# A change to a kernel

A Trainium2 kernel in raw Bass. Each change is traced through the code before it is run; then its result is given, and at the end why.

## The inputs

From the reference program:

~~~python
kernel_name = 'mk_xattn_ffn_d2_seqx_r4_04dcb5'
~~~

The reference program's inputs, by name, type and shape:

~~~text
x: float32 [1, 2048, 256]
ctx_768: float32 [1, 1601, 192]
L0_xattn_Wq: float32 [256, 512]
L0_xattn_Wk: float32 [192, 512]
L0_xattn_Wv: float32 [192, 512]
L0_xattn_Wo: float32 [512, 256]
L0_xattn_bo: float32 [256]
L0_ffn_W_exp: float32 [256, 1024]
L0_ffn_b_exp: float32 [1024]
L0_ffn_up_weights: float32 [10, 512, 2, 2]
L0_ffn_up_bias: float32 [1024]
L0_ffn_down_weights: float32 [10, 512, 2, 2]
L0_ffn_W_con: float32 [1024, 256]
L0_ffn_b_con: float32 [256]
L0_ffn_down_bias: float32 [256]
L1_xattn_Wq: float32 [256, 512]
L1_xattn_Wk: float32 [192, 512]
L1_xattn_Wv: float32 [192, 512]
L1_xattn_Wout: float32 [512, 256]
L1_xattn_bout: float32 [256]
L1_ffn_wqkv: float32 [2, 256, 1536]
L1_ffn_q_scale: float32 [2, 64]
L1_ffn_k_scale: float32 [2, 64]
L1_ffn_wo: float32 [2, 512, 256]
L1_ffn_ln_g: float32 [2, 256]
L1_ffn_ln_b: float32 [2, 256]
L1_ffn_w1: float32 [2, 256, 1364]
L1_ffn_b1: float32 [2, 1364]
L1_ffn_w2: float32 [2, 682, 256]
L1_ffn_b2: float32 [2, 256]
~~~

## The kernel

This version passes the check below. Parts that the changes do not touch are left out, as marked.

~~~python
import numpy as np
import concourse.bass as bass
from concourse import mybir
from contextlib import ExitStack
F32 = mybir.dt.float32
F32R = mybir.dt.float32r
BF16 = mybir.dt.bfloat16
ALU = mybir.AluOpType
ACT = mybir.ActivationFunctionType
AX = mybir.AxisListType
P = 128
NQ = 2048
D = 256
DT = D // P
NC_ = 1601
DC = 192
HEADS, DH = 8, 64
INNER = HEADS * DH
PAIRS = HEADS // 2
CH = 512
NCH = NQ // CH
LATE = NCH - 1
KT = -(-NC_ // P)
# ... lines 24 to 26 left out
HT0 = HID0 // P
# ... lines 28 to 38 left out
class Scope:
    def __init__(self, nc, tag):
        self.nc, self.tag, self.stack, self.sems = nc, tag, ExitStack(), []
# ... lines 42 to 48 left out
    def sb(self, name, shape, dt=F32):
        return self.stack.enter_context(self.nc.sbuf_tensor(f"{self.tag}_{name}", shape, dt))
    def over(self, name, at, shape, dt):
        return self.nc.alloc_sbuf_tensor_at(f"{self.tag}_{name}", shape, dt, offset=at)
    def ps(self, name, shape, dt=F32):
        return self.stack.enter_context(self.nc.psum_tensor(f"{self.tag}_{name}", shape, dt))
    def sem(self, name):
        self.sems.append(self.nc.alloc_semaphore(f"{self.tag}_{name}"))
        return self.sems[-1]
    def block(self):
        return self.stack.enter_context(self.nc.Block())
class Norm:
    def __init__(self, s, src, dst, ones_mean, eps, banks, source_ready=None):
        self.src, self.dst, self.ones_mean, self.eps, self.banks = src, dst, ones_mean, eps, banks
        self.source_ready = source_ready
        self.sq = s.sb("sq", [P, 2, DT, CH])
        self.std = s.sb("std", [P, 2, CH])
        self.rstd = s.sb("rstd", [P, 2, CH])
        self.mean_ps = s.ps("mean", [P, banks, CH])
        self.var_ps = s.ps("var", [P, banks, CH])
        self.mean_done = s.sem("mean_done")
        self.centred = s.sem("centred")
        self.squared = s.sem("squared")
        self.var_done = s.sem("var_done")
        self.std_done = s.sem("std_done")
        self.rstd_done = s.sem("rstd_done")
        self.normed = s.sem("normed")
# ... lines 76 to 82 stand in the diff
            pe.wait_ge(self.centred, c - self.banks + 1)
        for k in range(DT):
            last = pe.matmul(self.mean_ps[:, c % self.banks, :], self.ones_mean[:, :], self.src[:, k, self.chunk(c)],
                             start=k == 0, stop=k == DT - 1)
        last.then_inc(self.mean_done, 1)
    def variance(self, pe, c):
        pe.wait_ge(self.squared, c + 1)
        if c >= self.banks:
            pe.wait_ge(self.std_done, c - self.banks + 1)
        for k in range(DT):
            last = pe.matmul(self.var_ps[:, c % self.banks, :], self.ones_mean[:, :], self.sq[:, c % 2, k, :],
                             start=k == 0, stop=k == DT - 1)
        last.then_inc(self.var_done, 1)
    def centre(self, dve, c):
        dve.wait_ge(self.mean_done, c + 1)
        b = c % self.banks
        dve.tensor_tensor(self.dst[:, :, self.chunk(c)], self.src[:, :, self.chunk(c)],
                          self.mean_ps[:, b:b + 1, :].broadcast_to([P, DT, CH]), ALU.subtract).then_inc(self.centred, 1)
    def square(self, act, c):
        act.wait_ge(self.centred, c + 1)
        if c >= 2:
            act.wait_ge(self.var_done, c - 1)
        act.activation(self.sq[:, c % 2, :, :], self.dst[:, :, self.chunk(c)], ACT.Square).then_inc(self.squared, 1)
    def root(self, act, c):
        act.wait_ge(self.var_done, c + 1)
        if c >= 2:
            act.wait_ge(self.rstd_done, c - 1)
        act.activation(self.std[:, c % 2, :], self.var_ps[:, c % self.banks, :], ACT.Sqrt,
                       bias=self.eps[:, 0:1]).then_inc(self.std_done, 1)
    def invert(self, dve, c):
        dve.wait_ge(self.std_done, c + 1)
        if c >= 2:
            dve.wait_ge(self.normed, c - 1)
        dve.reciprocal(self.rstd[:, c % 2, :], self.std[:, c % 2, :]).then_inc(self.rstd_done, 1)
    def scale(self, pool, c):
        pool.wait_ge(self.rstd_done, c + 1)
        pool.wait_ge(self.squared, c + 1)
        part = self.dst[:, :, self.chunk(c)]
# ... lines 121 to 125 left out
def load_attention_weights(eng, done, w, wv_sb, wq, wk, wv):
    for dst, src in ((w[:, :, 0, :], wk), (wv_sb, wv)):
        eng.dma_start(dst[:, 0, :], src[0:P, :]).then_inc(done, 16)
        for h in range(2):
            eng.dma_start(dst[h * DH:(h + 1) * DH, 1, :], src[P:DC, :]).then_inc(done, 16)
# ... lines 131 to 142 left out
class Fold:
    def __init__(self, s):
        self.exp_u = s.sb("exp_u", [P, HT0, WD])
        self.within_t = s.sb("within_t", [P, HT0, P])
# ... lines 147 to 153 stand in the diff
    up_w, down_w = a["L0_ffn_up_weights"], a["L0_ffn_down_weights"]
    TX = NQ // P
    with Scope(nc, "load") as s:
# ... lines 157 to 170 left out
        c_in, w_in, exp_in, bias_in, hot_in, pairs_in, last_in, kept_in = [
            s.sem(n) for n in ("c_in", "w_in", "exp_in", "bias_in", "hot_in", "pairs_in", "last_in", "kept_in")]
# ... lines 173 to 182 left out
        norm = Norm(s, resid, hn, ones_mean, eps, 1, (taken, lambda c: DT * (c + 1)))
# ... lines 184 to 189 left out
        def _(sp):
            slow = dict(allow_slow_non_contiguous=True)
# ... lines 192 to 202 left out
                sp.dma_start(last_pairs[:, d, :, :], w[SPREAD].rearrange("k i j -> k (i j)").unsqueeze(0).broadcast_to([P, HT0 * P // 2, 4])).then_inc(last_in, 16)
            load_attention_weights(sp, w_in, *weights)
# ... lines 205 to 215 stand in the diff
                pool.wait_ge(norm.normed, d + 2)
# ... lines 217 to 221 left out
                for j in range(2):
                    rows = slice(j * P // 2, (j + 1) * P // 2)
                    pool.tensor_tensor(out[rows], factors[rows, :, :, :, j], before[rows], ALU.mult).then_inc(whole, 1)
                    pool.wait_ge(whole, 2 * d + j + 1)
            pool.memset(ident[:, :], 0.0).then_inc(ident_zero, 1)
            pool.memset(ones_mean[:, :], 1.0 / D).then_inc(consts, 1)
            pool.memset(ones64[:, :], 1.0).then_inc(consts, 1)
            pool.memset(eps[:, :], EPS).then_inc(consts, 1)
# ... lines 230 to 238 left out
        def _(pe):
            def turn(n):
                src, k, rows, tiles = groups[n]
# ... lines 242 to 339 left out
        def _(dve):
# ... lines 341 to 356 left out
            for n, (src, k, rows, tiles) in enumerate(groups):
# ... lines 358 to 360 left out
                dve.tensor_copy(dst[0:rows, k, t0:t0 + toks],
                                tp[0:rows, n % 4, :, :].rearrange("p j q -> p (j q)")[:, 0:toks]).then_inc(taken, 1)
# ... lines 363 to 374 left out
CHUNKS = PAIRS * NCH
STEPS = CHUNKS * KT
# ... lines 377 to 386 left out
DIVIDE_AT = 12
# ... lines 388 to 394 stand in the diff
    maxima = lambda g: [("max", g, qt, j) for j in range(4) for qt in range(4)]
    def group(g):
        p, u = divmod(g - 1, NCH)
        keys = units(p + 1, u) if p + 1 < PAIRS else []
# ... lines 399 to 414 left out
    norm = lambda kind: [(kind, 0, 0, 0)]
# ... lines 416 to 443 left out
    for n in range(STEPS + 2):
# ... lines 445 to 461 left out
        if g and g < CHUNKS:
            if t == SUMS_AFTER:
                out.append(("sums", g - 1, 0, 0))
            if t == DIVIDE_AT:
                out.append(("divide", g - 1, 0, 0))
    queries = [op for op in out if op[0] == "project" and op[2] >= 4 and op[1] * NCH + op[2] - 4 > 1]
    for op in queries:
# ... lines 469 to 473 left out
        if out[at - 1][0] == "invert":
# ... lines 475 to 482 stand in the diff
        k_hi = [s.sb(f"k_hi{b}", [P, KEYW], F32R) for b in range(2)]
# ... lines 484 to 498 left out
        st = s.ps("st", [P, 2, 2, CH])
        av = s.ps("av", [P, CH])
        ring = s.ps("ring", [P, RINGS, CH])
        consts_set = s.sem("consts_set")
        v_made, v_copied = s.sem("v_made"), s.sem("v_copied")
        ring_full, ring_read, sums_copied = s.sem("ring_full"), s.sem("ring_read"), s.sem("sums_copied")
        cast, k_copied, kd_made, kd_halved, kd_done = s.sem("cast"), s.sem("k_copied"), s.sem("kd_made"), s.sem("kd_halved"), s.sem("kd_done")
        topped, turned, shift_in = s.sem("topped"), s.sem("turned"), s.sem("shift_in")
        scored, exped, weighed, summed = s.sem("scored"), s.sem("exped"), s.sem("weighed"), s.sem("summed")
# ... lines 508 to 514 stand in the diff
        late = slice(LATE * CH, NQ)
# ... lines 516 to 519 left out
        units = {op[1:]: n for n, op in enumerate(op for op in order if op[0] == "project")}
# ... lines 521 to 548 left out
        def k_block(u):
# ... lines 550 to 558 stand in the diff
                    sp.wait_ge(ring_read, reads_at[op])
                    for h in range(2):
                        sp.dma_start(shift[h * DH:h * DH + 1, g % 2, :].bitcast(F32).rearrange("a (t q) -> a t q", q=P),
                                     negmax_t[4 * h:4 * h + 4, g % 2, :].bitcast(F32)).then_inc(shift_in, 16)
                if kind == "divide":
# ... lines 564 to 575 stand in the diff
        def _(pool):
            pool.memset(shift[:, :, :].bitcast(F32), 0.0).then_inc(consts_set, 1)
            pool.memset(ones_r[:, :].bitcast(F32), 1.0).then_inc(consts_set, 1)
            for op in order:
                kind, n, u, _ = op
                if kind == "scores":
                    g, t = divmod(n, KT)
                    if t == 0 or n >= STEPS - KT + LAST_ADDED:
                        continue
                    rows = key_rows(t)
                    pool.wait_ge(exped, n + 1)
                    if t == 1:
                        if g == 0:
                            pool.wait_ge(var_done, 1)
                        if g >= 2:
                            pool.wait_ge(ring_full, slots[("sums", g - 2, 0, 0)] + 1)
# ... lines 592 to 595 left out
                    pool.tensor_tensor(psum_p[0:rows, g % 2, :, :], probs[0:rows, n % PBUFS, :, :], a[0:rows],
                                       ALU.add).then_inc(summed, 1)
                if kind == "scale":
                    pool.wait_ge(rstd_done, 4)
                    pool.wait_ge(squared, 1)
                    part = hn[:, :, late]
                    pool.tensor_tensor(part, part, std.broadcast_to([P, DT, CH]), ALU.mult).then_inc(normed, 1)
# ... lines 603 to 608 left out
                if kind == "divide":
# ... lines 610 to 614 left out
                    if g >= 2:
                        pool.wait_ge(o_stored[g % 2], 16 * (g // 2))
                    pool.tensor_tensor(o_sb[:, g % 2, :], av_sb[:, g % 2, :], s_sb[:, g % 2, :], ALU.mult).then_inc(outed, 1)
        @block.scalar
        def _(act):
            for op in order:
                kind, p, u, t = op
                if kind == "project":
                    r = slots[op]
                    act.wait_ge(ring_full, r + 1)
                    if u < 4:
# ... lines 626 to 630 left out
                        act.activation(k_hi[p % 2][:, k_block(u)], ring[:, r % RINGS, 0:m], ACT.Copy).then_inc(cast, 1)
# ... lines 632 to 671 left out
        def _(dve):
            for op in order:
                kind, p, u, t = op
                if kind == "split":
                    r = slots[("project", p, u, 0)]
                    bank = ring[:, r % RINGS, :]
                    dve.wait_ge(cast, units[(p, u, 0)] + 1)
# ... lines 679 to 723 left out
                if kind == "centre":
                    dve.wait_ge(mean_done, 1)
                    dve.tensor_tensor(hn[:, :, late], resid[:, :, late], av[:, :].unsqueeze(1).broadcast_to([P, DT, CH]),
                                      ALU.subtract).then_inc(centred, 1)
                if kind == "recip":
# ... lines 729 to 734 stand in the diff
                    part = s_sb[:, g % 2, i * P:(i + 1) * P]
# ... lines 736 to 742 stand in the diff
                    pe.wait_ge(*slot_reads[r - RINGS])
            for op in order:
                kind, p, u, t = op
                r = slots.get(op)
                if kind in ("mean", "variance"):
                    if kind == "variance":
                        pe.wait_ge(squared, 1)
                    for k in range(DT):
                        rows = resid[:, k, late] if kind == "mean" else psum_p[:, 0, k, :]
                        last = pe.matmul(av[:, :], ones_mean[:, :], rows, start=k == 0, stop=k == DT - 1)
                    last.then_inc(mean_done if kind == "mean" else var_done, 1)
# ... lines 754 to 783 left out
                if kind == "max":
# ... lines 785 to 787 left out
                    if needed > in_place:
                        in_place = needed
                        pe.wait_ge(cast, needed)
# ... lines 791 to 795 left out
                if kind == "turn":
# ... lines 797 to 802 stand in the diff
                    pair = g // NCH
                    b = pair % 2
                    rows, keys = key_rows(kt), slice(kt * P, kt * P + key_rows(kt))
# ... lines 806 to 811 left out
                    if n >= 2:
                        pe.wait_ge(exped, n - 1)
                    terms = [(kd_hi[b], q_hi[g % QBUFS]), (kd_lo[b], q_hi[g % QBUFS]), (kd_hi[b], q_lo[g % QBUFS])]
                    for i, (a, x) in enumerate(terms):
                        for h in range(2):
# ... lines 817 to 822 stand in the diff
                            last = pe.matmul(st[0:rows, n % 2, h, :], ones_r[halves[h], :], shift[halves[h], g % 2, :],
                                             start=False, stop=True, skip_group_check=True)
                    last.then_inc(scored, 1)
                if kind == "values":
                    n = p
                    g, kt = divmod(n, KT)
                    rows, pair = key_rows(kt), g // NCH
                    pe.wait_ge(exped, n + 1)
# ... lines 831 to 839 left out
                if kind == "tilesum":
                    r = slots[("sums", CHUNKS - 1, 0, 0)]
                    rows = key_rows(p % KT)
# ... lines 843 to 845 left out
                    for h in range(2):
                        pe.matmul(ring[halves[h], r % RINGS, :], ones64[0:rows, :], probs[0:rows, p % PBUFS, h, :],
                                  start=begins, stop=False)
                if kind == "sums":
                    final = p == CHUNKS - 1
# ... lines 851 to 853 left out
                    for h in range(2):
                        last = pe.matmul(ring[halves[h], r % RINGS, :], ones64[:, :], psum_p[:, p % 2, h, :],
# ... lines 856 to 929 stand in the diff
                norm.square(act, c)
# ... lines 931 to 966 stand in the diff
        UPS = HT0 * (STAGES - WITHIN)
# ... lines 968 to 979 left out
        def factors(item):
# ... lines 981 to 983 left out
            own, other = (side, side), ((side, 1 - side) if d == 0 else (1 - side, side))
# ... lines 985 to 1003 stand in the diff
                    k, half = divmod(n, 2)
                    if n >= 2:
                        pe.wait_ge(act_freed, n - 1)
                    pe.wait_ge(combined, UPS if half else UPS - 4)
                    for j in range(4):
                        t = 4 * half + j
                        last = pe.transpose(ring[:, n % 2, j * P:(j + 1) * P], exp_t[:, t, k * P:(k + 1) * P], ident[:, :])
                    last.then_inc(ring_full, 1)
            def apply_down(n):
# ... lines 1013 to 1015 left out
                for j in range(2):
# ... lines 1017 to 1037 stand in the diff
                apply_down(n)
        @block.scalar
        def _(act):
            act.dma_start(con[0][:, :, :], a["L0_ffn_W_con"].rearrange("(t p) d -> p t d", p=P)).then_inc(con_in, 16)
            def keep(st, d, tiles=range(HT0)):
                for t in tiles:
                    item = (d, st, t)
                    m = number[item]
                    if m >= 4:
                        act.wait_ge(combined, m - 3)
                    if m == UPS:
                        act.wait_ge(con_in, 16)
                    if done_before(item):
                        act.wait_ge(combined, done_before(item))
                    wd = D if d else WD
                    act.activation(tmp[:, m % 4, 0:wd], source(item)[0][:, t, :], ACT.Copy, scale=factors(item)[0]).then_inc(kept, 1)
# ... lines 1054 to 1080 stand in the diff
        def _(dve):
            def combine(st, d, tiles=range(HT0)):
                for t in tiles:
                    item = (d, st, t)
                    m = number[item]
                    src, dst = source(item)
                    wd = D if d else WD
                    other = t ^ (1 << (st - WITHIN))
                    if m == UPS:
                        dve.wait_ge(con_in, 16)
                    dve.wait_ge(kept, m + 1)
                    if done_before(item):
                        dve.wait_ge(combined, done_before(item))
                    dve.scalar_tensor_tensor(dst[:, t, :], src[:, other, :], factors(item)[1], tmp[:, m % 4, 0:wd],
# ... lines 1095 to 1127 stand in the diff
            norm.scale_all(pool)
def butterfly_ffn_phase(nc, hn, w_up, b_up, w_down, b_out, resid, ones_mean, eps, *next_weights):
    STAGED = 4
    with Scope(nc, "ffn0") as s:
# ... lines 1132 to 1138 left out
        ps = s.ps("ps", [P, 2, CH])
        made = s.sem("made")
        gelued = s.sem("gelued")
        out_done = s.sem("out_done")
        added = s.sem("added")
# ... lines 1144 to 1146 left out
        norm = Norm(s, resid, hn, ones_mean, eps, 1, (added, lambda c: DT * (c + 1)))
# ... lines 1148 to 1154 left out
        def _(pe):
            def up(c):
                pe.wait_ge(x_split, c + 1)
                for j in range(HT0):
# ... lines 1159 to 1169 left out
                    last.then_inc(made, 1)
            def down(c):
                for m in range(DT):
# ... lines 1173 to 1175 left out
                    if n >= 2:
                        pe.wait_ge(added, n - 1)
# ... lines 1178 to 1193 left out
        def _(act):
            for n in range(NCH * HT0):
                c, j = divmod(n, HT0)
                act.wait_ge(made, n + 1)
                if n >= STAGED:
                    act.wait_ge(g_split, n - STAGED + 1)
                act.activation(gel[:, n % STAGED, :], hid[:, n % 4, :], ACT.Gelu, bias=b_up[:, j:j + 1]).then_inc(gelued, 1)
# ... lines 1201 to 1207 left out
        def _(dve):
            count = 0
            def split(dst, at, src, done):
                nonlocal count
                count += 1
                dve.tensor_copy(dst[0][at], src).then_inc(leading, 1)
                dve.wait_ge(leading, count)
                dve.tensor_tensor(dst[1][at], src, dst[0][at].bitcast(F32), ALU.subtract).then_inc(done, 1)
            def split_x(c):
                if c >= 2:
                    dve.wait_ge(made, (c - 1) * HT0)
                split(x, (slice(None), c % 2), hn[:, :, c * CH:(c + 1) * CH], x_split)
            def add(n):
                c, m = divmod(n, DT)
                dve.wait_ge(out_done, n + 1)
                part = resid[:, m, c * CH:(c + 1) * CH]
                dve.scalar_tensor_tensor(part, ps[:, m, :], b_out[:, m:m + 1], part, ALU.add, ALU.add).then_inc(added, 1)
# ... lines 1225 to 1228 left out
            for c in range(NCH + 1):
                if c + 1 < NCH:
                    split_x(c + 1)
                for j in range(HT0):
# ... lines 1233 to 1238 left out
                    if c == 0 and j in (3, 6):
                        half = (slice(None), slice(j // 6 * HT0 // 2, (j // 6 + 1) * HT0 // 2))
                        split(down_w, half, w_down[half], w_split)
# ... lines 1242 to 1251 stand in the diff
UNITS = 2 * PAIRS
# ... lines 1253 to 1274 left out
def layers_phase(nc, tag, a, wqkv, y, y_mid, resid, resid_at, resid_dram, cst, ident, ones_mean, eps):
    with Scope(nc, tag) as s:
        PB = 4
        wo = s.sb("wo", [P, PAIRS, D])
# ... lines 1279 to 1290 left out
        norm = sq[:, 0, :]
# ... lines 1292 to 1305 left out
        hn = s.over("hn", hn_at, [P, DT, CH], F32)
# ... lines 1307 to 1311 left out
        banks = s.ps("banks", [P, 4, CH])
# ... lines 1313 to 1316 left out
        sem = s.sem
# ... lines 1318 to 1322 left out
        exped, o_copied = sem("exped"), sem("o_copied")
# ... lines 1324 to 1354 left out
                sem, count = {"P": (squared, UNITS), "V": (v_copied, WPC), "B": (qk_done, UNITS)}[kind]
# ... lines 1356 to 1500 left out
            def mean(c, l):
                pe.wait_ge(mid_done, DT * (c + 1))
                back_free(pe, c, 0)
                for k in range(DT):
                    last = pe.matmul(back[:, 0, :], ones_mean[:, :], y_mid[:, k, toks(c, l, k)], start=k == 0, stop=k == DT - 1)
                last.then_inc(back_full, 1)
            def variance(c):
                pe.wait_ge(hsquared, c + 1)
                back_free(pe, c, 1)
                for k in range(DT):
                    last = pe.matmul(back[:, 1, :], ones_mean[:, :], gel[:, k, :], start=k == 0, stop=k == DT - 1)
                last.then_inc(back_full, 1)
# ... lines 1513 to 1826 left out
    for st in range(SPREAD):
# ... lines 1828 to 1830 left out
    def __init__(self, s, a, cst, y, y_mid, wqkv):
        self.a, self.cst, self.y, self.y_mid, self.wqkv = a, cst, y, y_mid, wqkv
        self.sel_t = s.sb("sel_t", [P, UNITS, P])
        self.loaded, self.sel_in, self.qkv_in, self.converted = [s.sem(n) for n in ("loaded", "sel_in", "qkv_in", "converted")]
        self.sel_done = s.sem("sel_done")
    def load(self, sp):
        sp.dma_start(self.sel_t[:, :, :], self.a["c_sel_t"]).then_inc(self.sel_in, 16)
        sp.dma_start(self.cst["low"][:, :], self.a["c_low"]).then_inc(self.loaded, 16)
        for i, n in enumerate(("mask", "mask_first")):
            sp.dma_start(self.cst[n][:, :], self.a["c_masks"][:, i, :]).then_inc(self.loaded, 16)
        sp.dma_start(self.cst["sel"][:, :, :], self.a["c_sel"]).then_inc(self.loaded, 16)
        sp.dma_start(self.wqkv[2][:, :, :], self.a["L1_ffn_wqkv"][0].rearrange("(k p) n -> p k n", p=P)).then_inc(self.qkv_in, 16)
        sp.dma_start(self.cst["table"][:, :, :], self.cst["tables"][:, :, 0:CH]).then_inc(self.loaded, 16)
        scales = self.cst["scales"]
        for l in range(LAYERS):
            for i, n in enumerate(("L1_ffn_q_scale", "L1_ffn_k_scale")):
                sv = self.a[n][l].rearrange("(p a) -> p a", a=1)
                for r in (0, DH):
                    sp.dma_start(scales[r:r + DH, l, i, 0:1], sv).then_inc(self.loaded, 16)
                    sp.dma_start(scales[r:r + DH // 2, l, i, 1:2], sv[DH // 2:DH]).then_inc(self.loaded, 16)
                    sp.dma_start(scales[r + DH // 2:r + DH, l, i, 1:2], sv[0:DH // 2]).then_inc(self.loaded, 16)
# ... lines 1852 to 1879 left out
def store_phase(nc, a, b, ident, out):
    TX = NQ // P
    with Scope(nc, "store") as s:
# ... lines 1883 to 1891 left out
        def _(pool):
            for c in range(NCH):
                part = slice(c * CH, (c + 1) * CH)
                pool.tensor_tensor(y[:, :, part], a[:, :, part], b[:, :, part], ALU.add).then_inc(summed, 1)
# ... lines 1896 to 1917 left out
def transformer_kernel(nc, a, out):
    with Scope(nc, "all") as s:
        ident = s.sb("ident", [P, P])
        ones_mean = s.sb("ones_mean", [P, P])
        ones64 = s.sb("ones64", [P, DH])
        eps = s.sb("eps", [P, 1])
        resid_at = -(-nc.sbuf_base // 32) * 32
        resid = s.sb("resid", [P, DT, NQ])
        o_dram = nc.dram_tensor("o_scratch", (INNER, NQ), F32, kind="Internal").ap()
        with Scope(nc, "ctx") as s1:
            ctx_t = s1.sb("ctx_t", [P, 2, NC_ + 1])
            hn = s1.sb("hn", [P, DT, NQ])
            with Scope(nc, "bf") as s2:
                w_up = s2.sb("w_up", [P, DT, HID0])
                w_down = s2.sb("w_down", [P, HT0, D])
                b_up = s2.sb("b_up", [P, HT0])
                b_out = s2.sb("b_out", [P, DT])
# ... lines 1935 to 1949 stand in the diff
        "L0_ffn_W_exp", "L0_ffn_b_exp", "L0_ffn_up_weights", "L0_ffn_up_bias", "L0_ffn_down_weights",
        "L0_ffn_W_con", "L0_ffn_b_con", "L0_ffn_down_bias",
        "L1_xattn_Wq", "L1_xattn_Wk", "L1_xattn_Wv", "L1_xattn_Wout", "L1_xattn_bout",
# ... lines 1953 to 1969 left out
~~~

## The check

Each version is built for the chip and then run in the instruction-level simulator with its race detector on. The run must end, and the outputs must be finite and agree with the reference within bounds. A version can fail by a data race, a semaphore race, a deadlock, NaN or inf, wrong values, a read of memory that it has not written, or a refusal by the build. The simulator fills memory that was never written with NaN and refuses most reads of bytes that still belong to an earlier tile.

## Change 1, to the kernel above

~~~diff
--- before.py
+++ after.py
@@ -76,7 +76,7 @@
     def chunk(self, c):
         return slice(c * CH, (c + 1) * CH)
     def mean(self, pe, c):
-        if self.source_ready:
+        if self.source_ready and self.source_ready[1](c) > 0:
             sem, count = self.source_ready
             pe.wait_ge(sem, count(c))
         if c >= self.banks:
@@ -147,7 +147,6 @@
         self.big = s.sb("big", [P, 2, (STAGES - WITHIN) * 4, 4])
         self.biases = s.sb("biases", [P, DT, 2])
         self.upb = s.sb("upb", [P, HT0])
-        self.o_bias = s.sb("o_bias", [P, DT])
 def load_phase(nc, a, ident, ones_mean, ones64, eps, resid, ctx_t, hn, fold, *weights):
     xv = a["x"].rearrange("b (t p) d -> p (b t) d", p=P)
     ctx = a["ctx_768"]
@@ -205,11 +204,10 @@
             for d, w in ((1, down_w), (0, up_w)):
                 sp.dma_start(fold.big[:, d, :, :], w[WITHIN:].rearrange("s (k p) i j -> (s k) p (i j)", p=P).rearrange("n p e -> p n e"),
                              **slow).then_inc(kept_in, 16)
-            sp.dma_start(fold.o_bias[:, :], a["L0_xattn_bo"].rearrange("(k p) -> p k", p=P), **slow).then_inc(kept_in, 16)
             sp.dma_start(fold.upb[:, :], a["L0_ffn_up_bias"].rearrange("(t p) -> p t", p=P), **slow).then_inc(kept_in, 16)
             for i, n in enumerate(("L0_ffn_b_con", "L0_ffn_down_bias")):
                 sp.dma_start(fold.biases[:, :, i], a[n].rearrange("(t p) -> p t", p=P), **slow).then_inc(kept_in, 16)
-            sp.wait_ge(kept_in, 16 * 6)
+            sp.wait_ge(kept_in, 16 * 5)
         @block.gpsimd
         def _(pool):
             def last_stage(d):
@@ -388,7 +386,10 @@
 LAST_ADDED = 8
 NORM_AT = {2 + 2 * i: [("recip", 0, i, 0)] for i in range(4)}
 NORM_AT[9] = [("scale", 0, 0, 0)]
-LAST_PAIR = CHUNKS - NCH
+TAIL = 2
+class Tail:
+    def __init__(self, w, w_src, bias, bias_src, rows):
+        self.w, self.w_src, self.bias, self.bias_src, self.rows = w, w_src, bias, bias_src, rows
 def attention_order():
     units = lambda p, u: [("project", p, u, 0), ("split", p, u, 0)]
     query = lambda g: units(g // NCH, 4 + g % NCH) if g < CHUNKS else []
@@ -475,8 +476,9 @@
             at -= 1
         out[at:at] = [op, ("split",) + op[1:]]
     g = CHUNKS - 1
-    return out + [("sums", g, 0, 0)] + [("invert", g, i, 0) for i in range(4)] + [("divide", g, 0, 0)]
-def attention_phase(nc, tag, resid, hn, ctx_t, w, wv, o_dram, ident, ones_mean, ones64, eps, ahead=None):
+    out += [("sums", g, 0, 0)] + [("invert", g, i, 0) for i in range(4)] + [("divide", g, 0, 0)]
+    return out + [("out", c, m, 0) for c in range(TAIL) for m in range(DT)]
+def attention_phase(nc, tag, resid, hn, ctx_t, w, wv, o_dram, ident, ones_mean, ones64, eps, out):
     with Scope(nc, tag) as s:
         q_hi = [s.sb(f"q_hi{b}", [P, CH], F32R) for b in range(QBUFS)]
         q_lo = [s.sb(f"q_lo{b}", [P, CH], F32R) for b in range(QBUFS)]
@@ -508,7 +510,7 @@
         av_copied = s.sem("av_copied")
         inverted, outed = s.sem("inverted"), s.sem("outed")
         o_stored = [s.sem(f"o_stored{i}") for i in range(2)]
-        ahead_in = s.sem("ahead_in")
+        w_in, rows_in, made, added = s.sem("w_in"), s.sem("rows_in"), s.sem("made"), s.sem("added")
         mean_done, centred, squared, var_done = s.sem("mean_done"), s.sem("centred"), s.sem("squared"), s.sem("var_done")
         std_done, rstd_done, normed = s.sem("std_done"), s.sem("rstd_done"), s.sem("normed")
         std = o_sb[:, 1:2, :]
@@ -550,9 +552,8 @@
             return slice(KCOLS[u][0], sum(KCOLS[u]))
         @block.sync
         def _(sp):
-            if ahead:
-                out_w, out_w_src, first_rows = ahead
-                sp.dma_start(out_w, out_w_src.rearrange("(k p) d -> p k d", p=P)).then_inc(ahead_in, 16)
+            sp.dma_start(out.w, out.w_src.rearrange("(k p) d -> p k d", p=P)).then_inc(w_in, 16)
+            sp.dma_start(out.bias, out.bias_src.rearrange("(k p) -> p k", p=P), allow_slow_non_contiguous=True).then_inc(w_in, 16)
             for op in order:
                 kind, g, _, _ = op
                 if kind == "turn":
@@ -564,12 +565,12 @@
                     p, c = divmod(g, NCH)
                     sp.wait_ge(outed, g + 1)
                     sp.dma_start(o_dram[p * P:(p + 1) * P, c * CH:(c + 1) * CH], o_sb[:, g % 2, :]).then_inc(o_stored[g % 2], 16)
-                    if ahead and g == LAST_PAIR + 1:
-                        sp.wait_ge(o_stored[LAST_PAIR % 2], 16 * (LAST_PAIR // 2 + 1))
+                    if p == PAIRS - 1 and 1 <= c <= TAIL:
+                        if c == TAIL:
+                            sp.wait_ge(cast, units[(PAIRS - 1, 4 + NCH - 1, 0)] + 1)
+                        sp.wait_ge(o_stored[(g - 1) % 2], 16 * ((g - 1) // 2 + 1))
                         for k in range(PAIRS):
-                            sp.dma_start(first_rows[k], o_dram[k * P:(k + 1) * P, 0:CH]).then_inc(ahead_in, 16)
-            if ahead:
-                sp.wait_ge(ahead_in, 16 * (PAIRS + 1))
+                            sp.dma_start(out.rows[c - 1][k], o_dram[k * P:(k + 1) * P, (c - 1) * CH:c * CH]).then_inc(rows_in, 16)
             for i in range(2):
                 sp.wait_ge(o_stored[i], 16 * CHUNKS // 2)
         @block.gpsimd
@@ -729,6 +730,11 @@
                     dve.wait_ge(std_done, 1)
                     part = std[:, 0, u * P:(u + 1) * P]
                     dve.reciprocal(part, part).then_inc(rstd_done, 1)
+                if kind == "out":
+                    n = DT * p + u
+                    dve.wait_ge(made, n + 1)
+                    part = resid[:, u, p * CH:(p + 1) * CH]
+                    dve.scalar_tensor_tensor(part, st[:, p, u, :], out.bias[:, u:u + 1], part, ALU.add, ALU.add).then_inc(added, 1)
                 if kind == "invert":
                     g, i = p, u
                     dve.wait_ge(sums_copied, g + 1)
@@ -736,7 +742,6 @@
                     dve.reciprocal(part, part).then_inc(inverted, 1)
         @block.tensor
         def _(pe):
-            pe.wait_ge(consts_set, 2)
             in_place = 0
             def ring_free(r):
                 if r >= RINGS:
@@ -797,6 +802,15 @@
                     ring_free(r)
                     pe.wait_ge(topped, p + 1)
                     pe.transpose(ring[0:8, r % RINGS, 0:P], top[:, p % 2, :], ident[:, :]).then_inc(ring_full, 1)
+                if kind == "out":
+                    if p == 0 and u == 0:
+                        pe.wait_ge(w_in, 32)
+                        pe.wait_ge(exped, STEPS)
+                    if u == 0:
+                        pe.wait_ge(rows_in, 16 * PAIRS * (p + 1))
+                    for k in range(PAIRS):
+                        last = pe.matmul(st[:, p, u, :], out.w[:, k, u * P:(u + 1) * P], out.rows[p][k], start=k == 0, stop=k == PAIRS - 1)
+                    last.then_inc(made, 1)
                 if kind == "scores":
                     n = p
                     g, kt = divmod(n, KT)
@@ -817,6 +831,8 @@
                             last = pe.matmul(st[0:rows, n % 2, h, :], a[halves[h], keys], x[halves[h], :],
                                              start=kt < 2 and i == 0, stop=kt >= 2 and i == 2, skip_group_check=True)
                     if kt < 2:
+                        if n == 0:
+                            pe.wait_ge(consts_set, 2)
                         if kt == 0:
                             pe.wait_ge(shift_in, 32 * (g + 1))
                         for h in range(2):
@@ -856,74 +872,73 @@
                                          start=not final, stop=True)
                     last.then_inc(ring_full, 1)
 class Output:
-    def __init__(self, s, o_dram, wo, bo, resid, banks):
-        self.o_dram, self.wo, self.bo, self.resid, self.banks = o_dram, wo, bo, resid, banks
+    def __init__(self, s, o_dram, wo, bo, resid):
+        self.o_dram, self.wo, self.bo, self.resid = o_dram, wo, bo, resid
         self.w = s.sb("o_w", [P, PAIRS, D])
         self.bias = s.sb("o_bias", [P, DT])
-        self.o = s.sb("o", [P, PAIRS, NQ])
-        self.ps = s.ps("o_ps", [P, banks, CH])
+        self.o = s.sb("o", [P, PAIRS, NQ - TAIL * CH])
+        self.ps = s.ps("o_ps", [P, DT * (NCH - TAIL), CH])
         self.w_in = s.sem("o_w_in")
         self.bias_in = s.sem("o_bias_in")
-        self.o_in = [s.sem(f"o_in{c}") for c in range(NCH)]
+        self.o_in = [s.sem(f"o_in{c}") for c in range(TAIL, NCH)]
         self.made = s.sem("o_made")
         self.added = s.sem("o_added")
-    def load_chunk(self, sp, c):
-        if c == 0:
-            sp.dma_start(self.w[:, :, :], self.wo.rearrange("(k p) d -> p k d", p=P)).then_inc(self.w_in, 16)
-        sp.dma_start(self.o[:, :, c * CH:(c + 1) * CH],
-                     self.o_dram[:, c * CH:(c + 1) * CH].rearrange("(k p) q -> p k q", p=P)).then_inc(self.o_in[c], 16)
-        if c == 0:
-            sp.dma_start(self.bias[:, :], self.bo.rearrange("(k p) -> p k", p=P), allow_slow_non_contiguous=True).then_inc(self.bias_in, 16)
-    def product(self, pe, i):
-        n, k = divmod(i, PAIRS)
-        c, m = divmod(n, DT)
-        if i == 0:
+    def load(self, sp):
+        sp.dma_start(self.w[:, :, :], self.wo.rearrange("(k p) d -> p k d", p=P)).then_inc(self.w_in, 16)
+        for c in range(TAIL, NCH):
+            i = c - TAIL
+            sp.dma_start(self.o[:, :, i * CH:(i + 1) * CH],
+                         self.o_dram[:, c * CH:(c + 1) * CH].rearrange("(k p) q -> p k q", p=P)).then_inc(self.o_in[i], 16)
+        sp.dma_start(self.bias[:, :], self.bo.rearrange("(k p) -> p k", p=P), allow_slow_non_contiguous=True).then_inc(self.bias_in, 16)
+    def product(self, pe, c, m):
+        i = c - TAIL
+        if i == 0 and m == 0:
             pe.wait_ge(self.w_in, 16)
-        if k == 0 and m == 0:
-            pe.wait_ge(self.o_in[c], 16)
-        if k == 0 and n >= self.banks:
-            pe.wait_ge(self.added, n - self.banks + 1)
-        last = pe.matmul(self.ps[:, n % self.banks, :], self.w[:, k, m * P:(m + 1) * P], self.o[:, k, c * CH:(c + 1) * CH],
-                         start=k == 0, stop=k == PAIRS - 1)
-        if k == PAIRS - 1:
-            last.then_inc(self.made, 1)
-    def add(self, dve, n):
-        c, m = divmod(n, DT)
+        if m == 0:
+            pe.wait_ge(self.o_in[i], 16)
+        for k in range(PAIRS):
+            last = pe.matmul(self.ps[:, DT * i + m, :], self.w[:, k, m * P:(m + 1) * P], self.o[:, k, i * CH:(i + 1) * CH],
+                             start=k == 0, stop=k == PAIRS - 1)
+        last.then_inc(self.made, 1)
+    def add(self, dve, c, m):
+        n = DT * (c - TAIL) + m
         if n == 0:
             dve.wait_ge(self.bias_in, 16)
         dve.wait_ge(self.made, n + 1)
         part = self.resid[:, m, c * CH:(c + 1) * CH]
-        dve.scalar_tensor_tensor(part, self.ps[:, n % self.banks, :], self.bias[:, m:m + 1], part,
-                                 ALU.add, ALU.add).then_inc(self.added, 1)
+        dve.scalar_tensor_tensor(part, self.ps[:, n, :], self.bias[:, m:m + 1], part, ALU.add, ALU.add).then_inc(self.added, 1)
 def output_phase(nc, tag, o_dram, wo, bo, resid, resid_dram, dst, ones_mean, eps, for_layers):
     with Scope(nc, tag) as s:
         constants = Constants(s, *for_layers)
         spilled = s.sem("spilled")
-        out = Output(s, o_dram, wo, bo, resid, 4)
-        norm = Norm(s, resid, dst, ones_mean, eps, 2, (out.added, lambda c: DT * (c + 1)))
+        out = Output(s, o_dram, wo, bo, resid)
+        norm = Norm(s, resid, dst, ones_mean, eps, 2, (out.added, lambda c: DT * (c + 1 - TAIL)))
         block = s.block()
         @block.sync
         def _(sp):
-            for c in range(NCH):
-                out.load_chunk(sp, c)
+            out.load(sp)
             constants.load(sp)
             for c in range(NCH):
-                sp.wait_ge(out.added, DT * (c + 1))
+                if c >= TAIL:
+                    sp.wait_ge(out.added, DT * (c + 1 - TAIL))
                 part = slice(c * CH, (c + 1) * CH)
                 sp.dma_start(resid_dram.rearrange("k p n -> p k n")[:, :, part], resid[:, :, part]).then_inc(spilled, 16)
             sp.wait_ge(spilled, 16 * NCH)
             sp.wait_ge(constants.loaded, 16 * LOADED)
         @block.tensor
         def _(pe):
-            per_chunk = DT * PAIRS
-            for c in range(NCH + 1):
-                for i in range(per_chunk):
-                    if c < NCH:
-                        out.product(pe, c * per_chunk + i)
-                    if c and i == PAIRS:
-                        norm.mean(pe, c - 1)
-                if c:
-                    norm.variance(pe, c - 1)
+            norm.mean(pe, 0)
+            norm.mean(pe, 1)
+            norm.variance(pe, 0)
+            norm.variance(pe, 1)
+            out.product(pe, 2, 0)
+            out.product(pe, 2, 1)
+            out.product(pe, 3, 0)
+            norm.mean(pe, 2)
+            out.product(pe, 3, 1)
+            norm.variance(pe, 2)
+            norm.mean(pe, 3)
+            norm.variance(pe, 3)
         @block.scalar
         def _(act):
             for c in range(NCH):
@@ -931,36 +946,39 @@
                 norm.root(act, c)
         @block.vector
         def _(dve):
-            for c in range(NCH + 1):
-                for m in range(DT):
-                    if c < NCH:
-                        out.add(dve, DT * c + m)
-                    if m == 0 and c:
-                        norm.centre(dve, c - 1)
-                if c:
-                    norm.invert(dve, c - 1)
+            norm.centre(dve, 0)
+            norm.centre(dve, 1)
+            norm.invert(dve, 0)
+            norm.invert(dve, 1)
+            out.add(dve, 2, 0)
+            out.add(dve, 2, 1)
+            norm.centre(dve, 2)
+            out.add(dve, 3, 0)
+            out.add(dve, 3, 1)
+            norm.centre(dve, 3)
+            norm.invert(dve, 2)
+            norm.invert(dve, 3)
             constants.convert_sel(dve)
         @block.gpsimd
         def _(pool):
             constants.convert_masks(pool)
             constants.split_weights(pool)
             norm.scale_all(pool)
-def mid_phase(nc, a, ident, w_up, b_up, w_down, b_out, o_dram, o_first, o_w, fold, resid, hn, ones_mean, eps):
+def mid_phase(nc, a, ident, w_up, b_up, w_down, b_out, o_dram, o_w, fold, resid, hn, ones_mean, eps):
     big, exp_u = fold.big, fold.exp_u
-    O_BANKS = 4
     with Scope(nc, "mid") as s:
         exp_t = s.sb("exp_t", [P, HT0, WD])
         con = [s.sb(f"con{i}", [P, HT0, D]) for i in range(2)]
         tmp = s.sb("tmp", [P, 4, WD])
-        o = s.sb("o", [P, PAIRS, NQ - CH])
+        o = s.sb("o", [P, PAIRS, NQ - TAIL * CH])
         ring = s.ps("ring", [P, 2, CH])
-        o_ps = s.ps("o_ps", [P, O_BANKS, CH])
+        o_ps = s.ps("o_ps", [P, DT * (NCH - TAIL), CH])
         con_in = s.sem("con_in")
-        o_in = [s.sem(f"o_in{c}") for c in range(1, NCH)]
+        o_in = [s.sem(f"o_in{c}") for c in range(TAIL, NCH)]
         ring_full, act_freed = s.sem("ring_full"), s.sem("act_freed")
         kept, combined = s.sem("kept"), s.sem("combined")
         made, added = s.sem("made"), s.sem("added")
-        norm = Norm(s, resid, hn, ones_mean, eps, 1, (added, lambda c: DT * (c + 1)))
+        norm = Norm(s, resid, hn, ones_mean, eps, 1, (added, lambda c: DT * (c + 1 - TAIL)))
         block = s.block()
         items = across_items()
         number = {item: n for n, item in enumerate(items)}
@@ -985,19 +1003,17 @@
             return [big[:, d, 4 * b + pair, 2 * i + j:2 * i + j + 1] for i, j in (own, other)]
         @block.sync
         def _(sp):
-            for c in range(1, NCH):
-                sp.dma_start(o[:, :, (c - 1) * CH:c * CH], o_dram[:, c * CH:(c + 1) * CH].rearrange("(k p) q -> p k q", p=P)).then_inc(o_in[c - 1], 16)
+            for c in range(NCH - TAIL):
+                sp.dma_start(o[:, :, c * CH:(c + 1) * CH],
+                             o_dram[:, (c + TAIL) * CH:(c + TAIL + 1) * CH].rearrange("(k p) q -> p k q", p=P)).then_inc(o_in[c], 16)
         @block.tensor
         def _(pe):
             def out_product(c, m):
-                n = DT * c + m
-                if c and m == 0:
-                    pe.wait_ge(o_in[c - 1], 16)
-                if n >= O_BANKS:
-                    pe.wait_ge(added, n - O_BANKS + 1)
+                n = DT * (c - TAIL) + m
+                if m == 0:
+                    pe.wait_ge(o_in[c - TAIL], 16)
                 for k in range(PAIRS):
-                    rows = o_first[k] if c == 0 else o[:, k, (c - 1) * CH:c * CH]
-                    last = pe.matmul(o_ps[:, n % O_BANKS, :], o_w[:, k, m * P:(m + 1) * P], rows, start=k == 0, stop=k == PAIRS - 1)
+                    last = pe.matmul(o_ps[:, n, :], o_w[:, k, m * P:(m + 1) * P], o[:, k, (c - TAIL) * CH:(c - TAIL + 1) * CH], start=k == 0, stop=k == PAIRS - 1)
                 last.then_inc(made, 1)
             def turn_up():
                 for n in range(4):
@@ -1017,21 +1033,17 @@
                     t = 2 * n + j
                     last = pe.matmul(ring[:, r % 2, j * D:(j + 1) * D], fold.within_t[:, t, :], con[1][:, t, :], start=True, stop=True)
                 last.then_inc(ring_full, 1)
-            out_product(0, 0)
-            out_product(0, 1)
-            out_product(1, 0)
             norm.mean(pe, 0)
-            out_product(1, 1)
-            out_product(2, 0)
             norm.variance(pe, 0)
             norm.mean(pe, 1)
+            out_product(2, 0)
             out_product(2, 1)
-            turn_up()
             norm.variance(pe, 1)
             norm.mean(pe, 2)
             out_product(3, 0)
             out_product(3, 1)
             norm.variance(pe, 2)
+            turn_up()
             norm.mean(pe, 3)
             norm.variance(pe, 3)
             for n in range(4):
@@ -1054,27 +1066,28 @@
             def take(r, dst):
                 act.wait_ge(ring_full, r + 1)
                 act.activation(dst, ring[:, r % 2, :], ACT.Copy).then_inc(act_freed, 1)
-            keep(7, 0)
+            keep(7, 0, range(4))
+            norm.square(act, 0)
+            keep(7, 0, range(4, HT0))
+            norm.root(act, 0)
             keep(8, 0)
-            keep(9, 0)
-            norm.square(act, 0)
+            norm.square(act, 1)
+            keep(9, 0, range(4))
+            norm.root(act, 1)
+            keep(9, 0, range(4, HT0))
+            norm.square(act, 2)
             keep(9, 1, range(4))
-            norm.root(act, 0)
-            norm.square(act, 1)
+            norm.root(act, 2)
             keep(9, 1, range(4, HT0))
             for n in range(4):
                 k, half = divmod(n, 2)
                 take(UP_OUT + n, w_up[:, k, half * CH:(half + 1) * CH])
-            norm.root(act, 1)
+            norm.square(act, 3)
             keep(8, 1, range(4))
-            norm.square(act, 2)
+            norm.root(act, 3)
             keep(8, 1, range(4, HT0))
-            norm.root(act, 2)
-            keep(7, 1, range(4))
-            norm.square(act, 3)
-            keep(7, 1, range(4, HT0))
-            norm.root(act, 3)
-            act.wait_ge(made, NCH * DT)
+            keep(7, 1)
+            act.wait_ge(made, (NCH - TAIL) * DT)
             for n in range(4):
                 take(DOWN_OUT + n, w_down[:, 2 * n:2 * n + 2, :].rearrange("p t d -> p (t d)"))
         @block.vector
@@ -1095,33 +1108,32 @@
                                              ALU.mult, ALU.add).then_inc(combined, 1)
             def add(c):
                 for m in range(DT):
-                    n = DT * c + m
+                    n = DT * (c - TAIL) + m
                     dve.wait_ge(made, n + 1)
                     part = resid[:, m, c * CH:(c + 1) * CH]
-                    dve.scalar_tensor_tensor(part, o_ps[:, n % O_BANKS, :], fold.o_bias[:, m:m + 1], part, ALU.add, ALU.add).then_inc(added, 1)
+                    dve.scalar_tensor_tensor(part, o_ps[:, n, :], b_out[:, m:m + 1], part, ALU.add, ALU.add).then_inc(added, 1)
+            norm.centre(dve, 0)
             combine(7, 0)
-            combine(8, 0)
-            add(0)
-            combine(9, 0)
-            norm.centre(dve, 0)
-            add(1)
+            norm.invert(dve, 0)
+            combine(8, 0, range(4))
+            norm.centre(dve, 1)
+            combine(8, 0, range(4, HT0))
+            add(2)
+            combine(9, 0, range(4))
+            norm.centre(dve, 2)
+            combine(9, 0, range(4, HT0))
+            add(3)
+            norm.invert(dve, 1)
             combine(9, 1, range(4))
-            norm.centre(dve, 1)
-            norm.invert(dve, 0)
-            add(2)
+            norm.invert(dve, 2)
             combine(9, 1, range(4, HT0))
-            norm.invert(dve, 1)
-            combine(8, 1, range(4))
-            norm.centre(dve, 2)
-            add(3)
-            combine(8, 1, range(4, HT0))
             norm.centre(dve, 3)
-            combine(7, 1, range(4))
-            norm.invert(dve, 2)
-            combine(7, 1, range(4, HT0))
+            combine(8, 1)
             norm.invert(dve, 3)
+            combine(7, 1)
             dve.wait_ge(combined, len(items))
             dve.tensor_tensor(b_up[:, :], exp_t[:, :, D], fold.upb[:, :], ALU.add)
+            dve.wait_ge(added, DT * (NCH - TAIL))
             dve.tensor_tensor(b_out[:, :], fold.biases[:, :, 0], fold.biases[:, :, 1], ALU.add)
         @block.gpsimd
         def _(pool):
@@ -1242,10 +1254,11 @@
                     if c >= 2 and j == 3:
                         norm.centre(dve, c - 2)
                 if c:
-                    for m in range(DT):
-                        add(DT * (c - 1) + m)
+                    add(DT * (c - 1))
                 if c >= 2:
                     norm.invert(dve, c - 2)
+                if c:
+                    add(DT * (c - 1) + 1)
         @block.gpsimd
         def _(pool):
             norm.scale_all(pool, LATE)
@@ -1935,15 +1948,18 @@
                 att_w = w_up[:, :, :].rearrange("p k (i n) -> p k i n", i=2)
                 att_wv = w_down[:, 0:HT0 // 2, :].rearrange("p (k i) d -> p k (i d)", k=2)
                 out_w = w_down[:, HT0 // 2:HT0, :]
-                first_rows = [att_wv[:, 0, :], att_wv[:, 1, :], att_w[:, 0, 0, :], att_w[:, 1, 0, :]]
+                tail_rows = [[att_wv[:, 0, :], att_wv[:, 1, :], att_w[:, 0, 0, :], att_w[:, 1, 0, :]],
+                             [hn[:, k, c * CH:(c + 1) * CH] for k in range(DT) for c in (NCH - 2, NCH - 1)]]
                 att_in = lambda l: [a[f"L{l}_xattn_W{n}"] for n in "qkv"]
                 with Scope(nc, "fold") as s3:
                     fold = Fold(s3)
                     load_phase(nc, a, ident, ones_mean, ones64, eps, resid, ctx_t, hn, fold, att_w, att_wv, *att_in(0))
-                    attention_phase(nc, "att0", resid, hn, ctx_t, att_w, att_wv, o_dram, ident, ones_mean, ones64, eps, (out_w, a["L0_xattn_Wo"], first_rows))
-                    mid_phase(nc, a, ident, w_up, b_up, w_down, b_out, o_dram, first_rows, out_w, fold, resid, hn, ones_mean, eps)
+                    attention_phase(nc, "att0", resid, hn, ctx_t, att_w, att_wv, o_dram, ident, ones_mean, ones64, eps,
+                                    Tail(out_w, a["L0_xattn_Wo"], b_out[:, :], a["L0_xattn_bo"], tail_rows))
+                    mid_phase(nc, a, ident, w_up, b_up, w_down, b_out, o_dram, out_w, fold, resid, hn, ones_mean, eps)
                 butterfly_ffn_phase(nc, hn, w_up, b_up, w_down, b_out, resid, ones_mean, eps, att_w, att_wv, *att_in(1))
-                attention_phase(nc, "att1", resid, hn, ctx_t, att_w, att_wv, o_dram, ident, ones_mean, ones64, eps)
+                attention_phase(nc, "att1", resid, hn, ctx_t, att_w, att_wv, o_dram, ident, ones_mean, ones64, eps,
+                                Tail(out_w, a["L1_xattn_Wout"], b_out[:, :], a["L1_xattn_bout"], tail_rows))
         y = gated_layers(nc, s, a, o_dram, resid, resid_at, ident, ones_mean, eps)
         store_phase(nc, resid, y, ident, out)
 _INS = ["x", "ctx_768", "L0_xattn_Wq", "L0_xattn_Wk", "L0_xattn_Wv", "L0_xattn_Wo", "L0_xattn_bo",
~~~

### Trace

1. The hunks, in order.
 - `Norm.mean`: the source wait is skipped when its count is not positive.
 - `Fold.o_bias` and its DMA are removed; the `kept_in` total goes from 6 to 5 increments of 16.
 - `TAIL = 2` and class `Tail` are added; "out" ops close the attention order.
 - `attention_phase`: semaphores `w_in, rows_in, made, added`; SP loads `out.w` and `out.bias`, then two batches of `out.rows`.
 - DVE "out" adds `st` and bias into `resid`; PE "out" writes `st[:, p, u, :]`.
 - The PE wait `consts_set >= 2` moves from the head of the program to the first scores op.
 - `Output`, `output_phase` and `mid_phase` handle chunks 2 and 3 only, in a new order.
 - FFN DVE: the second `add` moves after `norm.invert`.
 - The caller passes `tail_rows`, `out_w` and `b_out`.

2. `Norm.mean`. With DT = 2 the counts `DT * (c + 1 - TAIL)` are -2, 0, 2, 4 for c = 0..3. Chunks 0 and 1 of `resid` are finished in the attention block, so no wait is due in the next one. Chunk 2 waits for 2 adds and chunk 3 for 4, which matches `add(2)` and `add(3)`. The load and FFN lambdas stay positive. This closes.

3. `kept_in`. The remaining DMAs are two `big`, one `upb` and two `biases`: five, so 80. The wait agrees. The bias of `add` now comes from `b_out`, written by the attention's `out.bias` DMA. PE's `w_in >= 32` covers both loads, and DVE's `made` wait follows it. In mid, `b_out` is rewritten only after `added >= 4`, after all of its readers.

4. PSUM use by "out". `st` is `[P, 2, 2, CH]`, four banks. PE waits `exped >= STEPS` before the first "out", so the exponentials have read every score bank. The four products take four different banks, and each add waits `made >= n + 1`. No two engines meet in a bank.

5. Overwriting `hn` with the second rows. At p = 3, c = 2 (g = 14), SP waits `cast` for unit (3, 7, 0), the last query. That cast follows `ring_full` from the PE projection, and PE matmuls complete in order, so earlier reads of `hn` chunks 2 and 3 are finished. The project for chunk 15 must precede the scores of chunk 15, and the divide of 14 lies inside that chunk at t = 12, so no cycle arises. The first batch, g = 13, writes the same views at the same point as the former `LAST_PAIR + 1`.

6. `o_stored` before a batch. At g = 13 the wait is `o_stored[0] >= 16 * 7` = 112: stores 0, 2, .. 12 are seven. At g = 14 it is `o_stored[1] >= 112`: stores 1, .. 13 are seven. The rows of the earlier pairs are older still on the same parities or on the other one; pool's `o_stored` waits have retired those. The DRAM reads are covered.

7. `rows_in`. Batch 1 adds 4 × 16 = 64 and batch 2 another 64. PE waits 64 for p = 0 and 128 for p = 1. Does anything make batch 2 start after batch 1 has landed? SP waits `outed`, `cast` and `o_stored[1]` between them, and none of these follows the batch 1 reads. The Trainium skill's page on DMA says that two DMAs in flight on one semaphore can fill each other's count, since completion is not FIFO per issuing engine. So the value 64 can be met by a mixture of both batches. This is a real fault, late in the program, of the semaphore kind.

8. The moved `consts_set` wait. Pool begins with `pool.memset(shift[:, :, :].bitcast(F32), 0.0).then_inc(consts_set, 1)` and the `ones_r` memset. Who else writes `shift`? SP, at each "turn": `sp.wait_ge(ring_read, reads_at[op])`, then two DMAs into `shift[h * DH:h * DH + 1, g % 2, :]`. Counting lines from 558 to 564 shows that nothing is left out between those: SP itself never waits on `consts_set`.

9. How was the DMA ordered after the memset before? PE waited `consts_set >= 2` as its first instruction. The turn's transpose, its `ring_full`, the reader's `ring_read` and SP's wait all came after that, so the chain ran memset, PE, reader, SP. In the new version the first `consts_set` wait on PE stands in scores n = 0, under `if kt < 2`.

10. First trip, g = 0. The scores of n = 0 wait `shift_in >= 32`, which needs the DMAs of turn 0, so turn 0's transpose precedes scores 0 in PE's order. PE therefore releases turn 0 without having seen `consts_set`. The path is now projection, maxima, `topped`, transpose, `ring_full`, `ring_read`, SP. Does pool lie on it? Pool's printed work before scores is the two memsets; its `scale` comes at `NORM_AT[9]`, within the steps, and its adds wait `exped`. So the printed chain has no pool event.

11. Consequence. The memset covers all of `shift`, including partition rows 0 and 64 of slot 0, which the SP DMA writes. Two writes of the same bytes, from pool and from a DMA queue, have no ordering between them. PE's later `consts_set` and `shift_in` waits order each before the read but not one against the other. If the DMA were first, the memset would erase the shift; in time the memset is most likely first. For g = 1 the DMA goes to slot 1; turn 1 comes after scores 0 on PE, so from there on it is ordered. Only g = 0 is exposed. A `consts_set` wait of DVE or Act in the left-out lines could close it; no printed line does.

12. The remaining places. `mid_phase` sequence: PE's `mean(0)`, `variance(0)`, `mean(1)` wait `centred` and `squared`; DVE starts with `centre(0)`, and Act's `square(0)` follows `keep(7, 0, range(4))`, which needs no combine beyond its m - 3. `variance(1)` waits `square(1)`, after `keep(8, 0)`, which needs the `combine(7, 0)` items and up to four of stage 8. DVE issues `combine(8, 0, range(4))` before `centre(1)`, so Act can finish and no cycle appears. DVE's `add(2)` waits `made` from `out_product(2, ..)`, placed after `mean(1)` and before `variance(1)`, so it is reachable. In `output_phase`, two mean banks let `mean(0)` and `mean(1)` go ahead, and `mean(2)` waits `centred >= 1`. The FFN swap only delays one add: `ps` has one bank per m, and the following product waits on `added`.

13. Weighing. Two faults stand: the unordered memset and DMA on `shift` at the first turn, and the shared `rows_in` count at the tail. The first is met near the start of attention 0, long before the tail, and follows from happens-before on every schedule unless an unprinted wait closes it. The forecast is a data race on `shift`, with the semaphore race as the next candidate.

Verdict before the run: it fails with a data race (chance of passing: 10 in 100).

### Result

The version failed with a data race.

~~~text
RaceCondition: Single-core race (core 0)
WRITE(att0_shift) without proper synchronization with prior op WRITE(att0_shift) which is Pool instruction #18, but this WRITE is only synchronized with Pool instructions through #17. The current op is SDMA packets on HWDGE queue of SP (qSPDynamicHW) engines 0,1,2,3 (#34 on engine 0).
Prior Instruction I-564 :  PL Memset out=[dt.float32@att0_shift_set:[[1024, 128], [1, 1024]]] mode=Const constant=0  update:S[att0_consts_set]++1
Current Instruction I-470 :  SP DMACopy wait:S[att0_ring_read]>=35 out=[dt.float32@att0_shift_set:[[1024, 1], [128, 4], [1, 128]]] in=[dt.float32@att0_negmax_t_set:[[256, 4], [1, 1], [1, 128]]] queue=qSPDynamicHW mode=Copy oob_is_err=True cce_op=AluOpType.bypass single_packet=False ant_dge_precooked=False  update:S[att0_shift_in]+=16
~~~

## Trying a fix

Steps 9 to 11 found it: I-564, Pool #18, is the memset of `shift`; I-470 is the turn's SP DMA, released by `ring_read` >= 35 and synchronized with Pool only through #17. SP needs its own `consts_set` wait. Step 7's shared `rows_in` count is mended too.

~~~diff
--- before.py
+++ after.py
@@ -555,4 +555,5 @@
             sp.dma_start(out.w, out.w_src.rearrange("(k p) d -> p k d", p=P)).then_inc(w_in, 16)
             sp.dma_start(out.bias, out.bias_src.rearrange("(k p) -> p k", p=P), allow_slow_non_contiguous=True).then_inc(w_in, 16)
+            sp.wait_ge(consts_set, 2)
             for op in order:
                 kind, g, _, _ = op
@@ -569,4 +570,5 @@
                         if c == TAIL:
                             sp.wait_ge(cast, units[(PAIRS - 1, 4 + NCH - 1, 0)] + 1)
+                            sp.wait_ge(rows_in, 16 * PAIRS)
                         sp.wait_ge(o_stored[(g - 1) % 2], 16 * ((g - 1) // 2 + 1))
                         for k in range(PAIRS):
~~~

SP now passes both memsets before any turn's DMA, and Pool issues them with no wait in front, so no cycle arises. The second batch starts only after the first has landed: 64 counts the first batch alone. The first batch needs nothing later, so that wait ends as well. The main risk is a second fault in unprinted lines, such as the FFN order or uses of `hn`, which this early race hid. Chance of passing: 80 in 100.

The patched version passed the check.

The run confirms that the patched version passes the check; it was not run on a chip. The wait on `consts_set` cures the write race. The wait `rows_in` >= 64 closes step 7's shared count as well, but no run tested either hunk alone. It gives up the overlap between the two row batches: the second is issued only after the first has landed. One semaphore per batch would keep that overlap.

## Why change 1 failed

The rule is that two engines, or an engine and another engine's DMA queue, that write the same bytes need a chain of waits between them. It comes from the message; the Trainium skill's architecture overview adds that engines run in parallel and meet only through semaphores.

Before the change, PE's head wait ordered the memset before the transpose, and `ring_full` and `ring_read` passed that order to SP.

On a chip nothing orders the two writes either, and a late memset would zero the shift. The projections and maxima ahead of the DMA make that order improbable; not run.

The trace in hindsight. Steps 9 to 11 decided it, with the right cause.

Step 6 is false in "on the same parities or on the other one": batch 1 reads stores 0, 4, 8 and 12, all on `o_stored[0]`, and batch 2 reads 1, 5, 9 and 13, all on `o_stored[1]`. Its waits of 112 are right and cover them.

Step 11's "turn 1 comes after scores 0 on PE" and step 12's numbering of items rest on left-out lines. Step 12 is also false in letting mid's `mean(0)` wait: with one bank and a count of -2 it waits for nothing. Step 1's "handle chunks 2 and 3 only" holds for the output products and adds; both phases still normalise all four chunks.

The result settles the doubt in step 11 about an unseen wait: none ordered the pair. Step 7's mixture of the two batches in `rows_in` was not reached in the failing run, so no run shows it.

To carry over. When a wait on initialisation is moved later in one engine's program, list the other engines and queues that were ordered through it, and check that each is still ordered, by its own wait or a chain of them, before it reads or writes the initialised buffer.
